# A change to a kernel

A Trainium2 kernel in raw Bass. Each change is traced through the code before it is run; then its result is given, and at the end why.

## The inputs

The reference program's inputs, by name, type and shape:

~~~text
x: float32 [3125, 128]
src: int32 [53125]
dst: int32 [53125]
edge_type_8: int32 [53125]
edge_weight: float32 [53125]
L1_gnn_W1: float32 [128, 256]
L1_gnn_asrc1: float32 [4, 64]
L1_gnn_adst1: float32 [4, 64]
L1_gnn_b1: float32 [64]
L1_gnn_g1: float32 [64]
L1_gnn_be1: float32 [64]
L1_gnn_W2: float32 [64, 256]
L1_gnn_asrc2: float32 [4, 64]
L1_gnn_adst2: float32 [4, 64]
L1_gnn_b2: float32 [64]
L1_gnn_g2: float32 [64]
L1_gnn_be2: float32 [64]
L1_gnn_Wo: float32 [64, 128]
L1_gnn_bo: float32 [128]
L2_gnn_W: float32 [8, 128, 128]
L2_gnn_W0: float32 [128, 128]
L3_gnn_Wq: float32 [128, 128]
L3_gnn_Wk: float32 [128, 128]
L3_gnn_Wv: float32 [128, 128]
L3_gnn_Wo: float32 [128, 128]
L3_gnn_bo: float32 [128]
L3_gnn_W1: float32 [128, 256]
L3_gnn_b1: float32 [256]
L3_gnn_W2: float32 [256, 128]
L3_gnn_b2: float32 [128]
L3_gnn_bn1_g: float32 [128]
L3_gnn_bn1_b: float32 [128]
L3_gnn_bn2_g: float32 [128]
L3_gnn_bn2_b: float32 [128]
~~~

## The kernel

This version passes the check below. Parts that the changes do not touch are left out, as marked.

~~~python
from contextlib import ExitStack, contextmanager
import numpy as np
import concourse.bass as bass
import concourse.mybir as mybir
P = 128
N = 3125
E = 53125
D = 128
NB = -(-N // P)
NP = NB * P
TAIL = N - (NB - 1) * P
CH = -(-E // P)
# ... lines 13 to 16 left out
SLOTS = -(-(-(-E // P) + NB + 1) // (G * Q)) * G * Q
# ... lines 18 to 23 left out
HEADS, HID = 4, 64
NREL = 8
XH, DH = 8, 16
DFF = 256
EPS = 1e-5
SLOPE = 0.2
BIG = 1e30
CAP = 18
# ... lines 32 to 38 left out
i32 = mybir.dt.int32
# ... lines 40 to 65 left out
    def __init__(self, nc, ctx, dram):
        self.nc, self.ctx, self.dram = nc, ctx, dram
        self.sems = []
    def sem(self, name):
        self.sems.append(self.nc.alloc_semaphore(name=name))
        return self.sems[-1]
    def recycle(self):
        self.nc.clear_and_free_semaphores(self.sems)
        self.sems = []
        self.nc.all_engine_barrier()
    def sb(self, ctx, name, shape, dt=f32):
        return ctx.enter_context(self.nc.sbuf_tensor(name, shape, dt))
    def banks(self, ctx, name, n, shape=(P, 512)):
        return [ctx.enter_context(self.nc.psum_tensor(f"{name}{i}", list(shape), f32)) for i in range(n)]
def chained(eng, sem, start=0):
    count = [start]
    def then(ins):
        count[0] = count[0] + 1
        ins.then_inc(sem, 1)
        eng.wait_ge(sem, count[0])
    return then
def load_constants(c):
    nc = c.nc
    made, loaded, zeroed = c.sem("made"), c.sem("x_loaded"), c.sem("x_zeroed")
    c.ident = c.sb(c.ctx, "ident", [P, P])
# ... lines 91 to 120 left out
        c.rows = c.sb(ctx, "rows", [P, CH, NF])
# ... lines 122 to 130 left out
SLOT_PARTS = 4
# ... lines 132 to 134 left out
    nc, dram = c.nc, c.dram
# ... lines 136 to 147 left out
        before = c.sb(ctx, "before", [P, P])
# ... lines 149 to 156 left out
        cleared, loaded, consts, step, totals, sums, ends_known, ends_turned, blocks, blocks_turned, row_known, listed = (
            c.sem(n) for n in ("cleared", "edges_loaded", "bin_consts", "bin_step", "bin_totals", "bin_sums", "ends_known",
                               "ends_turned", "blocks_known", "blocks_turned", "block_row_known", "blocks_listed"))
# ... lines 160 to 291 left out
        cleared, written, step, known, stored = (c.sem(f"order_{n}") for n in ("cleared", "written", "step", "known", "stored"))
        copied = c.sem("order_copied")
# ... lines 294 to 329 left out
    nc, places, rows, bin_f = c.nc, c.places, c.rows, c.bin_f
# ... lines 331 to 341 left out
        cleared, step, placed, empties, staged = (
            c.sem(n) for n in ("places_cleared", "place_step", "places_known", "empties_written", "rows_staged"))
# ... lines 344 to 414 left out
        loaded, turned, padded, copied = (c.sem(f"{name}_{n}") for n in ("places_loaded", "places_turned", "padded", "copied"))
# ... lines 416 to 464 left out
    _, blocks = c.nc.values_load_multi_w_load_instructions(
        c.block_of_slot[0:1, ds(n * G, G)], engines=(engine,), min_val=0, max_val=NB - 1,
        skip_runtime_bounds_check_because="binning clamps them to NB - 1")
# ... lines 468 to 477 left out
    for _ in range(3):
# ... lines 479 to 492 left out
def project(c, name, source, k, products, weights_ready=None):
    nc = c.nc
    TB, RB = 2, 6 - len(products) % 2
    with ExitStack() as ctx:
        xT = c.sb(ctx, f"{name}_T", [k, NP])
        pt = c.banks(ctx, f"{name}_pt", TB)
        pr = c.banks(ctx, f"{name}_pr", RB)
        turned, copied, done, out = (c.sem(f"{name}_{n}") for n in ("turned", "copied", "products", "out"))
# ... lines 501 to 536 left out
def spread(ap, n, parts=P):
    return ap.rearrange("(o n) -> o n", o=1).to_broadcast([parts, n])
# ... lines 539 to 543 left out
HALF = CAP // 2
# ... lines 545 to 549 left out
def width(b):
    return P if b < NB - 1 else TAIL
# ... lines 552 to 566 left out
        one = c.sb(ctx, "one_bf", [P, 1], bf16)
        total = c.sb(ctx, "cnt_total", [P, 2])
        ps = [ctx.enter_context(nc.psum_tensor(f"cnt_ps{i}", [P, 1024], f32)) for i in range(2)]
        pd, pt = c.banks(ctx, "deg_ps", 2)
        step, made, known, src_hot, dve_hot, act_hot, apart_known, used, as_int, digits, unpacked, degrees, totalled, checked = (
            c.sem(f"cnt_{n}") for n in ("step", "made", "known", "src_hot", "dve_hot", "act_hot", "apart_known", "used", "as_int",
                                        "digits", "unpacked", "degrees", "totalled", "checked"))
# ... lines 574 to 577 left out
        groups = [list(tiles_of(b))[h:h + HALF] for b in range(NB) for h in range(0, len(tiles_of(b)), HALF)]
# ... lines 579 to 728 left out
    loaded, turned, copied = (c.sem(f"cnt_{n}") for n in ("places_loaded", "places_turned", "copied"))
# ... lines 730 to 755 left out
        c_h, tmp = c.sb(ctx, "c_h", [P, NB]), c.sb(ctx, "hop_tmp", [P, NB])
# ... lines 757 to 760 left out
        step, summed, split = (c.sem(f"hop_{n}") for n in ("step", "summed", "split"))
# ... lines 762 to 839 left out
def propagate_by_edges(c):
    nc = c.nc
    table = nc.dram_tensor("hop_table", [NP, D], f32).ap()
    with ExitStack() as ctx:
# ... lines 844 to 846 left out
        rows = c.sb(ctx, "rows_hop", [P, Q, G, D])
# ... lines 848 to 851 left out
        staged, hot, summed, added, step, scaled, tabled = (
# ... lines 853 to 919 left out
def degrees_by_edges(c):
    nc = c.nc
    with ExitStack() as ctx:
        onehot = c.sb(ctx, "onehot_deg", [P, G, P])
        ps = c.banks(ctx, "degedge_ps", 1)[0]
        hot, summed, added = (c.sem(f"degedge_{n}") for n in ("hot", "summed", "added"))
        with every_engine(nc) as block:
# ... lines 927 to 934 left out
            def _(dve):
                nc.vector.memset(c.deg[:, :], 0.0).then_inc(added, 1)
                dve.wait_ge(added, 1)
                with dve.Fori(0, GROUPS) as n:
# ... lines 939 to 943 left out
                    for j in range(G):
                        dve.wait_ge(added, n * G + j + 1)
                        a = c.deg[:, ds(blks[j], 1)]
                        nc.vector.tensor_tensor(a, a, ps[:, j:j + 1], ALU.add).then_inc(added, 1)
                dve.wait_ge(added, SLOTS + 1)
                nc.vector.tensor_scalar(c.deg[:, :], c.deg[:, :], 1.0, None, ALU.max).then_inc(added, 1)
                dve.wait_ge(added, SLOTS + 2)
def count_and_choose(c):
# ... lines 952 to 954 left out
    c.general = c.sb(c.ctx, "general", [1, 1], i32)
    dense = ExitStack()
    counts = c.sb(dense, "counts", [P, NB, N], bf16)
    count_edges(c, counts)
    general = nc.values_load(c.general[0:1, 0:1], min_val=0, max_val=1)
    c.recycle()
    with nc.If(general == 0):
        propagate_dense(c, counts)
        dense.close()
        c.recycle()
# ... lines 965 to 972 stand in the diff
        norm_x(c, "hop_norm_e")
        c.recycle()
        with ExitStack() as ctx:
            load_slots(c, ctx, "gat_edge")
            gat_stack(c)
        c.recycle()
        with ExitStack() as ctx:
            load_slots(c, ctx, "edge")
            relate(c)
# ... lines 982 to 987 stand in the diff
F = HEADS * HID
FW = F + HEADS
RW = FW + HEADS
SPAN = P + 128
EVEN_TILES = NB * CAP
MASKS_AT = CAP - 1
SETS = [range(b, b + 4) for b in range(0, 20, 4)] + [range(20, 22), range(22, 24), range(24, 25)]
SET_DONE = {blocks[-1]: i for i, blocks in enumerate(SETS)}
assert [b for blocks in SETS for b in blocks] == list(range(NB))
class NormTiles:
    def __init__(self, c, ctx, name):
        m = max(len(blocks) for blocks in SETS)
# ... lines 1000 to 1005 stand in the diff
    for i, b in enumerate(blocks):
        last = v.bn_stats(t.stats[:, i, :], at(b))
    then(last)
    for i in range(m):
# ... lines 1010 to 1022 stand in the diff
class Tiles:
    def __init__(self, c, ctx, y):
        def sb(name, shape, dt=f32):
            return c.sb(ctx, f"t_{name}", shape, dt)
        M = HEADS * CAP
        self.src, self.rel = (sb(n, [P, SLOTS], i32) for n in ("src", "rel"))
        self.dst, self.wgt, self.last = (sb(n, [P, SLOTS]) for n in ("dst", "wgt", "last"))
        self.node = sb("node", [P, 1])
        self.rows = sb("rows", [P, RING_BLOCKS * CAP, RW])
        self.onehot = sb("onehot", [P, HOT_BLOCKS * CAP, P])
        self.dst_wide = sb("dst_wide", [P, 2, CAP * P], f16)
        self.turned = sb("turned", [P, 2, CAP * P], bf16)
        self.apart = sb("apart", [P, CAP * P], f16)
        self.own = sb("own", [P, NB, F + 2 * HEADS])
        self.hidden = y
# ... lines 1038 to 1047 left out
        self.wo, self.bo = sb("wo", [HID, D]), sb("bo", [P, D])
        self.w_rel, self.w_out = sb("w_rel", [D, NREL + 1, D]), sb("w_out", [D, D])
        self.turned_x, self.turned_all = sb("turned_x", [HID, 2, 4 * P]), sb("turned_all", [P, 4 * P])
# ... lines 1051 to 1053 left out
        weights = sb("weights", [P, 2 * (F + 2 * HEADS)])
        self.fresh = fresh[0:M, 0:NB * (SPAN + 1)].rearrange("p (b e) -> p b e", b=NB)
        self.kvq = fresh[:, :].bitcast(f32)[:, 0:8 * 3 * D].rearrange("p (s f) -> p s f", s=8)
        self.stage = stage
        flat = stage[:, :, :].rearrange("p s f -> p (s f)")
        self.spare = flat.bitcast(f16)
# ... lines 1060 to 1066 stand in the diff
        self.pr = c.banks(ctx, "t_product_ps", 2)
        self.iota = self.top_ps[:, 384:384 + P]
        self.weight = self.seen_ps[:, 432:432 + CAP * HEADS].rearrange("p (t h) -> p t h", h=HEADS)
    def query(self, b):
# ... lines 1071 to 1082 left out
class Enter:
    def __init__(self, c, t, table):
# ... lines 1085 to 1088 left out
        at, wide = 4 * F, SLOT_PARTS * P
# ... lines 1090 to 1093 left out
        flat = t.rows[:, MASKS_AT:, :].rearrange("p s f -> p (s f)").bitcast(f16)
# ... lines 1095 to 1101 left out
            c.sem(f"enter_{n}") for n in ("weights", "others", "prepared", "cleared", "loaded", "local", "rowed", "following", "tiles_turned", "tiles_copied",
                                          "windows", "step", "spread", "numbered", "turned", "copied", "products", "out", "tabled", "known"))
# ... lines 1104 to 1118 left out
        for tile, at in ((self.this, EDGE0), (self.prior, EDGE0 - 1)):
# ... lines 1120 to 1138 left out
        for i, blocks in enumerate(SETS):
# ... lines 1140 to 1153 left out
        c, t, blocks = self.c, self.t, SETS[i]
# ... lines 1155 to 1201 left out
        then = chained(dve, self.step)
# ... lines 1203 to 1240 left out
    lo, m = blocks[0], len(blocks)
    return queue.dma_start(table[lo * P:(lo + m) * P, :].rearrange("(b p) f -> p b f", p=P), t.own[:, lo:lo + m, 0:FW])
class IntoLayer:
    def __init__(self, c, t, table):
        self.c, self.t, self.table = c, t, table
        self.turned, self.copied, self.done, self.out, self.tabled, self.known, self.step = (
            c.sem(f"into2_{n}") for n in ("turned", "copied", "products", "out", "tabled", "known", "step"))
    def pe(self, pe, layer, i):
        c, t, blocks = self.c, self.t, SETS[i]
        pe.wait_ge(layer.normed, i + 1)
        if i:
            pe.wait_ge(self.copied, i)
        for j, b in enumerate(blocks):
            last = c.nc.tensor.transpose(t.pt[0:HID, j * P:(j + 1) * P], t.hidden[:, b, 0:HID], c.ident[:, :])
        last.then_inc(self.turned, 1)
        pe.wait_ge(self.copied, i + 1)
        for j, b in enumerate(blocks):
            if b >= 2:
                pe.wait_ge(self.out, b - 1)
            c.nc.tensor.matmul(t.pr[b % 2][:, 0:F + 2 * HEADS], t.turned_x[0:HID, i % 2, j * P:(j + 1) * P], t.w[1], start=True, stop=True).then_inc(self.done, 1)
    def act(self, act, layer, i):
        c, t, blocks = self.c, self.t, SETS[i]
        m = len(blocks) * P
        act.wait_ge(self.turned, i + 1)
        if i >= 2:
            act.wait_ge(self.done, SETS[i - 2][-1] + 1)
        c.nc.scalar.activation(t.turned_x[0:HID, i % 2, 0:m], t.pt[0:HID, 0:m], ACT.Relu).then_inc(self.copied, 1)
        for b in blocks:
            act.wait_ge(self.done, b + 1)
            c.nc.scalar.copy(t.own[:, b, :], t.pr[b % 2][:, 0:F + 2 * HEADS]).then_inc(self.out, 1)
        act.wait_ge(self.out, blocks[-1] + 1)
        store_set(act, self.table, t, blocks).then_inc(self.tabled, 16)
# ... lines 1273 to 1276 left out
    def dve(self, dve, layer, i):
        dve.wait_ge(self.out, SETS[i][-1] + 1)
        then = chained(dve, self.step, 4 * i)
        parts_of_scores(self.c, then, self.t, SETS[i]).then_inc(self.known, 1)
        dve.wait_ge(self.known, i + 1)
class IntoRelations:
    def __init__(self, c, t, table):
        self.c, self.t, self.table = c, t, table
        self.early, self.late = 0, 0
        self.turned, self.copied, self.done, self.added, self.normed, self.step, self.x_turned, self.x_copied, self.x_done, self.x_out = (
            c.sem(f"into_rel_{n}") for n in ("turned", "copied", "products", "added", "normed", "step", "x_turned", "x_copied", "x_products", "x_out"))
        self.tabled = [c.sem(f"into_rel_tabled{q}") for q in range(3)]
    def pe(self, pe, layer, i):
        c, t, blocks = self.c, self.t, SETS[i]
        pe.wait_ge(layer.normed, i + 1)
        if i:
            pe.wait_ge(self.added, i)
        if self.late:
            pe.wait_ge(self.x_copied, self.late)
        for j, b in enumerate(blocks):
            last = c.nc.tensor.transpose(t.pt[0:HID, j * P:(j + 1) * P], t.hidden[:, b, 0:HID], c.ident[:, :])
        last.then_inc(self.turned, 1)
        pe.wait_ge(self.copied, i + 1)
        for j, b in enumerate(blocks):
            last = c.nc.tensor.matmul(t.pt[:, j * P:(j + 1) * P], t.turned_x[:, i % 2, j * P:(j + 1) * P], t.wo[:, :], start=True, stop=True)
        last.then_inc(self.done, 1)
        self.early += 1
    def pe_late(self, pe, i):
        c, t, blocks = self.c, self.t, SETS[i]
# ... lines 1306 to 1320 left out
    def act(self, act, layer, i):
        c, t, m = self.c, self.t, len(SETS[i]) * P
        act.wait_ge(self.turned, i + 1)
        if i >= 2:
            act.wait_ge(self.done, i - 1)
        c.nc.scalar.activation(t.turned_x[:, i % 2, 0:m], t.pt[0:HID, 0:m], ACT.Relu).then_inc(self.copied, 1)
    def act_late(self, act, i):
        c, t, blocks = self.c, self.t, SETS[i]
# ... lines 1329 to 1333 left out
        rows = self.table.rearrange("(r n) f -> n r f", r=NREL)
# ... lines 1335 to 1344 left out
    def dve(self, dve, layer, i):
        c, t, blocks, v = self.c, self.t, SETS[i], self.c.nc.vector
        lo, m = blocks[0], len(blocks)
        x = c.x[:, lo:lo + m, :]
        dve.wait_ge(self.done, i + 1)
        v.tensor_tensor(x, x, t.pt[:, 0:m * P].rearrange("p (b f) -> p b f", f=D), ALU.add).then_inc(self.added, 1)
        dve.wait_ge(self.added, i + 1)
        then = chained(dve, self.step, NORM_STEPS * i)
        norm_set(c, then, t.norm, blocks, lambda b: c.x[:, b, :]).then_inc(self.normed, 1)
        dve.wait_ge(self.normed, i + 1)
# ... lines 1355 to 1366 left out
    for lo in range(0, len(ks), 6):
        m = min(6, len(ks) - lo)
        last = v.tensor_tensor(t.onehot[:, hot_at(ks[lo]):hot_at(ks[lo]) + m, :], t.iota.rearrange("p (o d) -> p o d", o=1).to_broadcast([P, m, P]),
                               t.dst[:, ks[lo]:ks[lo] + m].rearrange("p (j o) -> p j o", o=1).to_broadcast([P, m, P]), ALU.is_equal)
    return last
class TurnedHots:
    def __init__(self, c, name):
        self.wide, self.apart_made, self.turned_made, self.looked = (c.sem(f"{name}_{n}") for n in ("wide", "apart", "turned", "looked"))
    def sp(self, sp, row, earlier=None):
        t = self.t
        if earlier is not None:
            sp.wait_ge(earlier.turned_made, NB)
        for b in range(NB):
            if b >= 2:
                sp.wait_ge(self.turned_made, b - 1)
            at, n = EDGE0 + b * CAP * P, len(tiles_of(b)) * P
            sp.dma_start(t.dst_wide[:, b % 2, 0:n], row[at:at + n].rearrange("(o e) -> o e", o=1).to_broadcast([P, n])).then_inc(self.wide, 16)
            sp.wait_ge(self.wide, 16 * (b + 1))
# ... lines 1385 to 1394 left out
class Layer(TurnedHots):
    def __init__(self, c, t, number, table, tabled, known, after):
        self.c, self.t, self.table, self.after = c, t, table, after
        self.number, self.tabled, self.scores_known = number, tabled, known
        name = f"layer{number + 1}"
        super().__init__(c, name)
        (self.step, self.hot, self.kept, self.laid, self.raised, self.lifted, self.viewed, self.lg,
         self.weighed, self.exped, self.ready, self.summed, self.own_logit, self.own_exped, self.own_ready, self.freed, self.normed) = (
            c.sem(f"{name}_{n}") for n in ("step", "hot", "kept", "laid", "raised", "lifted", "viewed", "logits",
                                           "weighed", "exped", "ready", "summed", "own_logit", "own_exped", "own_ready", "freed", "normed"))
        self.gathered = [c.sem(f"{name}_gathered{q}") for q in range(RING_BLOCKS)]
# ... lines 1406 to 1504 left out
    def dve(self, dve):
# ... lines 1506 to 1524 left out
        def weigh(b):
# ... lines 1526 to 1528 left out
            both, now, logit = t.es[:, b % 2, :, 1:n + 1, :], t.scores[:, :, 0:n, :], t.logit[:, b % 2, 0:n, :]
# ... lines 1530 to 1561 left out
        def norm(i):
            blocks = SETS[i]
            at = t.hidden[:, blocks[0]:blocks[-1] + 1, 0:HID]
# ... lines 1565 to 1589 left out
        norm(len(SETS) - 1)
        self.after.dve(dve, self, len(SETS) - 2)
        self.after.dve(dve, self, len(SETS) - 1)
# ... lines 1593 to 1606 stand in the diff
            pe.wait_ge(self.loaded, 48)
        else:
            pe.wait_ge(self.copied, i)
        pe.wait_ge(layer.normed, i + 1)
        for j, b in enumerate(blocks):
            last = c.nc.tensor.transpose(t.pt[:, j * P:(j + 1) * P], c.x[:, b, :], c.ident[:, :])
        last.then_inc(self.turned, 1)
        pe.wait_ge(self.copied, i + 1)
        for j, b in enumerate(blocks):
            if b >= 2:
                pe.wait_ge(self.out, b - 1)
            c.nc.tensor.matmul(t.pr[b % 2][:, 0:3 * D], t.turned_all[:, j * P:(j + 1) * P], t.w_kvq, start=True, stop=True).then_inc(self.done, 1)
    def act(self, act, layer, i):
# ... lines 1620 to 1622 left out
        if i:
            act.wait_ge(self.done, blocks[0])
        c.nc.scalar.copy(t.turned_all[:, 0:m], t.pt[:, 0:m]).then_inc(self.copied, 1)
        half = blocks[0] // 4 % 2
        for b in blocks:
            if b >= 8 and b % 4 == 0:
                act.wait_ge(self.tabled[half], 16 * self.stored[half])
# ... lines 1630 to 1633 left out
        lo, m = blocks[0], len(blocks)
        act.dma_start(self.table[lo * P:(lo + m) * P, :].rearrange("(b p) f -> p b f", p=P), t.kvq[:, lo % 8:lo % 8 + m, 0:2 * D]).then_inc(self.tabled[half], 16)
        self.stored[half] += 1
    def dve(self, dve, layer, i):
        c, t, blocks, v = self.c, self.t, SETS[i], self.c.nc.vector
        lo, m = blocks[0], len(blocks)
        query = t.kvq[:, lo % 8:lo % 8 + m, 2 * D:]
        parts = [t.own[:, lo:lo + m, :].bitcast(bf16)[:, :, n * D:(n + 1) * D] for n in range(3)]
        dve.wait_ge(self.out, blocks[-1] + 1)
        then = chained(dve, self.step, 3 * i)
        then(v.tensor_copy(parts[0], query))
        then(v.tensor_tensor(query, query, parts[0], ALU.subtract))
        then(v.tensor_copy(parts[1], query))
        v.tensor_tensor(parts[2], query, parts[1], ALU.subtract).then_inc(self.split, 1)
class Relations:
    def __init__(self, c, t, table, tabled, after):
        self.c, self.t, self.table, self.tabled, self.after = c, t, table, tabled, after
        self.step, self.hot, self.summed, self.freed, self.normed = (c.sem(f"relations_{n}") for n in ("step", "hot", "summed", "freed", "normed"))
        self.gathered = [c.sem(f"relations_gathered{q}") for q in range(RING_BLOCKS)]
# ... lines 1653 to 1662 left out
    def act(self, act):
        for i in range(len(SETS)):
            self.after.act(act, self, i)
    def pe(self, pe):
        c, t = self.c, self.t
        for b in range(NB):
            if b - 1 in SET_DONE:
                self.after.pe(pe, self, SET_DONE[b - 1])
            ks = tiles_of(b)
            if b >= 2:
                pe.wait_ge(self.freed, b - 1)
            pe.wait_ge(self.hot, b + 1)
            pe.wait_ge(self.gathered[b % RING_BLOCKS], arrived(b))
            for n, k in enumerate(ks):
                c.nc.tensor.matmul(t.pa[b % 2][:, 0:D], t.onehot[:, hot_at(k), :], t.rows[:, slot(k), 0:D], start=(n == 0), stop=(n == len(ks) - 1)).then_inc(self.summed, 1)
        self.after.pe(pe, self, len(SETS) - 1)
    def dve(self, dve):
# ... lines 1680 to 1687 left out
        def close(b):
            dve.wait_ge(self.summed, tiles_of(b)[-1] + 1)
            total = t.own[:, b, 0:D]
            v.tensor_tensor(total, total, t.pa[b % 2][:, 0:D], ALU.add).then_inc(self.freed, 1)
            dve.wait_ge(self.freed, b + 1)
            then(v.scalar_tensor_tensor(c.x[:, b, :], total, t.rdeg[:, b:b + 1], c.x[:, b, :], ALU.mult, ALU.add))
            if b in SET_DONE:
                norm_set(c, then, t.norm, SETS[SET_DONE[b]], lambda n: c.x[:, n, :]).then_inc(self.normed, 1)
                dve.wait_ge(self.normed, SET_DONE[b] + 1)
        make_hots(0)
        for b in range(NB):
            if b + 1 < NB:
                make_hots(b + 1)
            if b - 1 in SET_DONE:
                self.after.dve(dve, self, SET_DONE[b - 1])
# ... lines 1703 to 1736 stand in the diff
QUADS = [sum(len(quads_of(n)) for n in range(b)) for b in range(NB + 1)]
class Cross(TurnedHots):
    def __init__(self, c, t, table, tabled, split, after):
        self.c, self.t, self.table, self.tabled, self.split, self.after = c, t, table, tabled, split, after
        super().__init__(c, "cross")
        self.step, self.hot, self.viewed, self.reduced, self.clipped, self.exped, self.ready, self.summed, self.freed = (
            c.sem(f"cross_{n}") for n in ("step", "hot", "viewed", "reduced", "clipped", "exped", "ready", "summed", "freed"))
        self.gathered = [c.sem(f"cross_gathered{q}") for q in range(RING_BLOCKS)]
        self.looked_ps = [t.es_ps, t.seen_ps]
# ... lines 1746 to 1749 left out
    def pool(self, pool):
        c, t = self.c, self.t
        for half, tabled in enumerate(self.tabled):
            pool.wait_ge(tabled, 16 * sum(blocks[0] // 4 % 2 == half for blocks in SETS))
# ... lines 1754 to 1803 left out
    def dve(self, dve):
# ... lines 1805 to 1810 left out
        def rows_of(b, tiles, lo, hi):
            at = slot(b * CAP)
# ... lines 1813 to 1837 left out
        def messages(b):
            dve.wait_ge(self.exped, b + 1)
            for tiles in quads_of(b):
                m = len(tiles)
                at = rows_of(b, tiles, D, 2 * D).rearrange("p t (h f) -> p t h f", h=XH)
                weight = self.weight(b)[:, tiles[0]:tiles[-1] + 1, :].rearrange("p t (h o) -> p t h o", o=1).to_broadcast([P, m, XH, DH])
                v.tensor_tensor(at, at, weight, ALU.mult).then_inc(self.ready, 1)
        def close(b):
# ... lines 1846 to 1849 left out
            v.tensor_tensor(t.hidden[:, b, :].rearrange("p (h f) -> p h f", h=XH), acc[:, 0:D].rearrange("p (h f) -> p h f", h=XH),
                            t.rz[:, :].rearrange("p (h o) -> p h o", o=1).to_broadcast([P, XH, DH]), ALU.mult).then_inc(self.freed, 1)
# ... lines 1852 to 1865 left out
def layers_by_blocks(c, y):
    nc = c.nc
    tables = [nc.dram_tensor(f"gat_table{i + 1}", [NP, FW], f32).ap() for i in range(2)]
    rel_table = nc.dram_tensor("rel_table_b", [NREL * NP, D], f32).ap()
    kv_table = nc.dram_tensor("kv_table_b", [NP, 2 * D], f32).ap()
    with ExitStack() as ctx:
        t = Tiles(c, ctx, y)
        enter = Enter(c, t, tables[0])
# ... lines 1874 to 1880 stand in the diff
            @block.sync
            def _(sp):
                enter.sp(sp)
                first.sp(sp, enter.row)
# ... lines 1885 to 1890 stand in the diff
                pool.wait_ge(enter.tiles_copied, 1)
                first.pool(pool, enter.spread)
                second.pool(pool)
# ... lines 1894 to 1896 left out
            def _(act):
                enter.act(act)
                act.wait_ge(enter.numbered, 1)
                first.act(act)
# ... lines 1901 to 1906 stand in the diff
                first.pe(pe)
# ... lines 1908 to 1913 stand in the diff
                dve.wait_ge(enter.spread, 16 * HEADS)
                dve.wait_ge(enter.numbered, 1)
                first.dve(dve)
# ... lines 1917 to 1922 stand in the diff
    with every_engine(nc) as block:
        @block.sync
        def _(sp):
            sp.dma_start(out[0:(NB - 1) * P, :].rearrange("(b p) f -> p b f", p=P), y[:, 0:NB - 1, :]).then_inc(stored, 16)
            sp.dma_start(out[(NB - 1) * P:N, :], y[0:TAIL, NB - 1, :]).then_inc(stored, 16)
            sp.wait_ge(stored, 32)
def sum_pass(c, name, table, index, acc):
    nc = c.nc
    with ExitStack() as ctx:
# ... lines 1932 to 1935 left out
        staged, hot, summed, added = (c.sem(f"{name}_{n}") for n in ("staged", "hot", "summed", "added"))
# ... lines 1937 to 1978 left out
def attend(c, name, source, k, w_in, asrc_in, adst_in, bias_in, g_in, b_in, hidden):
    nc = c.nc
    F = HEADS * HID
# ... lines 1982 to 1984 left out
    with ExitStack() as ctx:
# ... lines 1986 to 1991 left out
        with ExitStack() as wctx:
            w = c.sb(wctx, f"{name}_w", [k, F + 2 * HEADS])
            a = c.sb(wctx, f"{name}_a", [k, 2, F])
            loaded, step = c.sem(f"{name}_w_loaded"), c.sem(f"{name}_w_step")
# ... lines 1996 to 2017 left out
        with ExitStack() as fctx:
            rden = c.sb(fctx, f"{name}_rden", [P, NB, HEADS])
            sq = c.sb(fctx, f"{name}_sq", [P, NB, HID])
            mean, var = (c.sb(fctx, f"{name}_{n}", [P, NB]) for n in ("mean", "var"))
# ... lines 2022 to 2038 left out
def attention_maxima(c, name, h_table, s_table, acc, es_node, top, ed_max, es_edge):
    nc = c.nc
    with ExitStack() as ctx:
# ... lines 2042 to 2048 left out
        pt = c.banks(ctx, f"{name}_turn_a", Q)
# ... lines 2050 to 2053 left out
        with every_engine(nc) as block:
# ... lines 2055 to 2066 left out
            def _(act):
# ... lines 2068 to 2070 left out
                with act.Fori(0, ITERS) as i:
                    for q in range(Q):
                        n = i * Q + q
                        act.wait_ge(turned, n + 1)
                        nc.scalar.activation(outside[:, q, :, :], pt[q][:, :].rearrange("p (j e) -> p j e", j=G), ACT.Identity,
                                             bias=minus[:, :], scale=BIG).then_inc(masked, 1)
# ... lines 2077 to 2131 left out
def attention_sums(c, name, h_table, acc, es_node, ed_max, es_edge):
    nc = c.nc
    F = HEADS * HID
# ... lines 2135 to 2308 left out
def relate(c):
    nc, d = c.nc, c.dram
    table = nc.dram_tensor("rel_table", [NREL * NP, D], f32).ap()
    with ExitStack() as ctx:
        acc = c.sb(ctx, "rel_acc", [P, NB, D])
        with ExitStack() as wctx:
# ... lines 2315 to 2317 left out
            R = 4
# ... lines 2319 to 2340 left out
def transform(c):
    nc, d = c.nc, c.dram
    table = nc.dram_tensor("kv_table", [NP, 2 * D], f32).ap()
# ... lines 2344 to 2514 left out
def batch_norm(c, name, y, bias, gain, shift):
    nc = c.nc
    with ExitStack() as ctx:
        sq = c.sb(ctx, f"{name}_sq", [P, NB, D])
        mean, var, rstd, tmp = (c.sb(ctx, f"{name}_{n}", [P, D]) for n in ("mean", "var", "rstd", "tmp"))
# ... lines 2520 to 2553 left out
def mlp(c, name, y, w1, b1, w2, out):
    nc = c.nc
    A = DFF // P
    with ExitStack() as ctx:
        yT = c.sb(ctx, f"{name}_yT", [P, NP])
        hT = c.sb(ctx, f"{name}_hT", [P, A, NP])
        pt = c.banks(ctx, f"{name}_mlp_pt", 2)
        ph = c.banks(ctx, f"{name}_mlp_ph", 3)
        po = c.banks(ctx, f"{name}_mlp_po", 3)
        turned, copied, first, relu, second, summed = (c.sem(f"{name}_mlp_{n}") for n in ("turned", "copied", "first", "relu", "second", "summed"))
        chunks = [(b, min(4, NB - b)) for b in range(0, NB, 4)]
        with every_engine(nc) as block:
            @block.tensor
            def _(pe):
# ... lines 2568 to 2580 left out
                for b in range(NB):
# ... lines 2582 to 2586 left out
                    last.then_inc(second, 1)
            @block.scalar
            def _(act):
                for n, (b0, m) in enumerate(chunks):
                    act.wait_ge(turned, n + 1)
                    nc.scalar.copy(yT[:, b0 * P:(b0 + m) * P], pt[n % 2][:, 0:m * P]).then_inc(copied, 1)
                for n, (b0, m) in enumerate(chunks):
                    for a in range(A):
                        k = n * A + a
                        act.wait_ge(first, k + 1)
                        nc.scalar.activation(hT[:, a, b0 * P:(b0 + m) * P], ph[k % 3][:, 0:m * P], ACT.Relu, bias=b1[:, a:a + 1]).then_inc(relu, 1)
            @block.vector
            def _(dve):
                for b in range(NB):
                    dve.wait_ge(second, b + 1)
                    nc.vector.tensor_tensor(out[:, b, :], y[:, b, :], po[b % 3][:, 0:D], ALU.add).then_inc(summed, 1)
def build(nc, dram):
    with ExitStack() as ctx:
        c = Core(nc, ctx, dram)
# ... lines 2606 to 2612 stand in the diff
          'L3_gnn_Wo', 'L3_gnn_bo', 'L3_gnn_W1', 'L3_gnn_b1', 'L3_gnn_W2', 'L3_gnn_b2', 'L3_gnn_bn1_g',
          'L3_gnn_bn1_b', 'L3_gnn_bn2_g', 'L3_gnn_bn2_b']
def kernel(**inputs):
# ... lines 2616 to 2618 left out
    arrays, dram = {}, {}
    for name in INPUTS:
        a = np.ascontiguousarray(inputs[name])
        arrays[f"in_{name}"] = a
        dram[name] = nc.dram_tensor(f"in_{name}", a.shape, mybir.dt.from_np(a.dtype), kind="ExternalInput").ap()
    dram["out"] = nc.dram_tensor("out_0", (N, D), f32, kind="ExternalOutput").ap()
    build(nc, dram)
    return run(nc, [arrays], core_ids=[0]).results[0]["out_0"]
~~~

## The check

Each version is built for the chip and then run in the instruction-level simulator with its race detector on. The run must end, and the outputs must be finite and agree with the reference within bounds. A version can fail by a data race, a semaphore race, a deadlock, NaN or inf, wrong values, a read of memory that it has not written, or a refusal by the build. The simulator fills memory that was never written with NaN and refuses most reads of bytes that still belong to an earlier tile.

## Change 1, to the kernel above

~~~diff
--- before.py
+++ after.py
@@ -965,8 +965,6 @@
         with ExitStack() as ctx:
             y = c.sb(ctx, "y_fast", [P, NB, D])
             layers_by_blocks(c, y)
-            c.recycle()
-            finish(c, ctx, "fast", y)
         c.recycle()
     with nc.Else():
         propagate_by_edges(c)
@@ -982,6 +980,7 @@
             c.recycle()
             transform(c)
         c.recycle()
+        store(c, c.x)
 EDGE0 = 65
 RING_BLOCKS = 3
 HOT_BLOCKS = 2
@@ -1000,6 +999,14 @@
         self.stats = c.sb(ctx, f"{name}_stats", [P, m, 6])
         self.both = c.sb(ctx, f"{name}_both", [P, m, 2])
         self.var, self.half, self.root, self.tmp = (c.sb(ctx, f"{name}_{n}", [P, m]) for n in ("var", "half", "root", "tmp"))
+def inverse_root(v, then, var, half, root, tmp):
+    v.tensor_scalar(half, var, -0.5, None, ALU.mult)
+    then(v.tensor_scalar(tmp.bitcast(i32), var.bitcast(i32), 1, None, ALU.arith_shift_right))
+    then(v.tensor_scalar(root.bitcast(i32), tmp.bitcast(i32), -1.0, float(0x5F3759DF), ALU.mult, ALU.add))
+    for _ in range(3):
+        then(v.tensor_tensor(tmp, root, root, ALU.mult))
+        then(v.tensor_tensor(tmp, tmp, half, ALU.mult))
+        then(v.scalar_tensor_tensor(root, tmp, 1.5, root, ALU.add, ALU.mult))
 def norm_set(c, then, t, blocks, at):
     v, m = c.nc.vector, len(blocks)
     var, half, root, tmp = (x[:, 0:m] for x in (t.var, t.half, t.root, t.tmp))
@@ -1010,13 +1017,7 @@
         last = v.bn_aggr(t.both[:, i, :], t.stats[:, i, :])
     then(last)
     then(v.tensor_scalar(var, t.both[:, 0:m, 1], EPS, None, ALU.add))
-    v.tensor_scalar(half, var, -0.5, None, ALU.mult)
-    then(v.tensor_scalar(tmp.bitcast(i32), var.bitcast(i32), 1, None, ALU.arith_shift_right))
-    then(v.tensor_scalar(root.bitcast(i32), tmp.bitcast(i32), -1.0, float(0x5F3759DF), ALU.mult, ALU.add))
-    for _ in range(3):
-        then(v.tensor_tensor(tmp, root, root, ALU.mult))
-        then(v.tensor_tensor(tmp, tmp, half, ALU.mult))
-        then(v.scalar_tensor_tensor(root, tmp, 1.5, root, ALU.add, ALU.mult))
+    inverse_root(v, then, var, half, root, tmp)
     for i, b in enumerate(blocks):
         last = v.tensor_scalar(at(b), at(b), t.both[:, i, 0:1], root[:, i:i + 1], ALU.subtract, ALU.mult)
     return last
@@ -1060,7 +1061,10 @@
         self.prod = flat[:, 0:8 * D].rearrange("p (q j f) -> p q j f", q=2, j=4)
         self.score = flat[:, 8 * D:8 * D + 2 * CAP * XH].rearrange("p (q j h) -> p q j h", q=2, j=CAP)
         self.w = [weights[0:k, i * (F + 2 * HEADS):(i + 1) * (F + 2 * HEADS)] for i, k in enumerate((D, HID))]
-        self.w_kvq = weights[:, 0:3 * D]
+        self.w_kvq, self.last_shift = weights[:, 0:3 * D], weights[:, 3 * D:4 * D]
+        self.vectors = {n: weights[:, 4 * D + i:4 * D + i + 1] for i, n in enumerate(("bo", "bn1_g", "bn1_b", "bn2_g", "b2"))}
+        self.b1 = weights[:, 4 * D + 5:4 * D + 7]
+        self.sums = sb("sums", [P, len(SETS) * 6 + 16])
         self.es_ps, self.top_ps, self.seen_ps = c.banks(ctx, "t_small_ps", 3)
         self.pa = c.banks(ctx, "t_sum_ps", 2)
         self.pt = c.banks(ctx, "t_turn_ps", 1)[0]
@@ -1593,14 +1597,20 @@
 class IntoCross:
     def __init__(self, c, t, table):
         self.c, self.t, self.table = c, t, table
-        self.loaded, self.turned, self.copied, self.done, self.out, self.split, self.step = (
-            c.sem(f"into_x_{n}") for n in ("loaded", "turned", "copied", "products", "out", "split", "step"))
+        self.loaded, self.small, self.turned, self.copied, self.done, self.out, self.split, self.step = (
+            c.sem(f"into_x_{n}") for n in ("loaded", "small", "turned", "copied", "products", "out", "split", "step"))
         self.tabled = [c.sem(f"into_x_tabled{h}") for h in range(2)]
         self.stored = [0, 0]
     def sp(self, sp, earlier):
         sp.wait_ge(earlier.done, NB)
         for i, n in enumerate("kvq"):
             sp.dma_start(self.t.w_kvq[:, i * D:(i + 1) * D], self.c.dram[f"L3_gnn_W{n}"]).then_inc(self.loaded, 16)
+        d = self.c.dram
+        sp.dma_start(self.t.last_shift, spread(d["L3_gnn_bn2_b"], D)).then_inc(self.small, 16)
+        for n, tile in self.t.vectors.items():
+            sp.dma_start(tile, d[f"L3_gnn_{n}"].rearrange("(p o) -> p o", o=1)).then_inc(self.small, 16)
+        for a in range(2):
+            sp.dma_start(self.t.b1[:, a:a + 1], d["L3_gnn_b1"][a * P:(a + 1) * P].rearrange("(p o) -> p o", o=1)).then_inc(self.small, 16)
     def pe(self, pe, layer, i):
         c, t, blocks = self.c, self.t, SETS[i]
         if i == 0:
@@ -1703,34 +1713,196 @@
             close(b)
         self.after.dve(dve, self, len(SETS) - 1)
 class IntoSum:
-    def __init__(self, c, t):
-        self.c, self.t = c, t
-        self.turned, self.copied, self.done, self.added = (c.sem(f"into_sum_{n}") for n in ("turned", "copied", "products", "added"))
+    def __init__(self, c, t, small):
+        self.c, self.t, self.small = c, t, small
+        self.turned, self.copied, self.done, self.out, self.measured, self.shifted = (
+            c.sem(f"into_sum_{n}") for n in ("turned", "copied", "products", "out", "measured", "shifted"))
+        self.y = t.hidden[:, :, :].rearrange("p b f -> p (b f)")
+    def nodes(self, i):
+        return slice(SETS[i][0] * P, SETS[i][-1] * P + width(SETS[i][-1]))
     def pe(self, pe, layer, i):
         c, t, blocks = self.c, self.t, SETS[i]
+        n = self.nodes(i).stop - self.nodes(i).start
         pe.wait_ge(layer.freed, blocks[-1] + 1)
         if i:
             pe.wait_ge(self.copied, i)
         for j, b in enumerate(blocks):
             last = c.nc.tensor.transpose(t.pt[:, j * P:(j + 1) * P], t.hidden[:, b, :], c.ident[:, :])
         last.then_inc(self.turned, 1)
+        if i >= 2:
+            pe.wait_ge(self.out, i - 1)
+        for j, b in enumerate(blocks):
+            w = width(b)
+            c.nc.tensor.matmul(t.pr[i % 2][:, j * P:j * P + w], c.x[0:w, b, :], c.ident[0:w, 0:w], start=(j == 0), stop=False)
         pe.wait_ge(self.copied, i + 1)
-        if i >= 2:
-            pe.wait_ge(self.added, i - 1)
-        for j, b in enumerate(blocks):
-            last = c.nc.tensor.matmul(t.pr[i % 2][:, j * P:(j + 1) * P], t.turned_all[:, j * P:(j + 1) * P], t.w_out[:, :], start=True, stop=True)
-        last.then_inc(self.done, 1)
+        c.nc.tensor.matmul(t.pr[i % 2][:, 0:n], t.w_out[:, :], t.turned_all[:, 0:n], start=False, stop=True).then_inc(self.done, 1)
     def act(self, act, layer, i):
         c, t, m = self.c, self.t, len(SETS[i]) * P
+        n = self.nodes(i).stop - self.nodes(i).start
         act.wait_ge(self.turned, i + 1)
         if i:
             act.wait_ge(self.done, i)
         c.nc.scalar.copy(t.turned_all[:, 0:m], t.pt[:, 0:m]).then_inc(self.copied, 1)
+        if i == 0:
+            act.wait_ge(self.small, 16 * 8)
+        act.wait_ge(self.done, i + 1)
+        c.nc.scalar.activation(self.y[:, self.nodes(i)], t.pr[i % 2][:, 0:n], ACT.Identity, bias=t.vectors["bo"]).then_inc(self.out, 1)
     def dve(self, dve, layer, i):
-        c, t, blocks = self.c, self.t, SETS[i]
-        lo, m = blocks[0], len(blocks)
-        dve.wait_ge(self.done, i + 1)
-        c.nc.vector.tensor_tensor(t.hidden[:, lo:lo + m, :], t.pr[i % 2][:, 0:m * P].rearrange("p (b f) -> p b f", f=D), c.x[:, lo:lo + m, :], ALU.add).then_inc(self.added, 1)
+        c, t, blocks, v = self.c, self.t, SETS[i], self.c.nc.vector
+        x = c.x[:, blocks[0]:blocks[-1] + 1, :]
+        dve.wait_ge(self.out, i + 1)
+        v.bn_stats(t.sums[:, i * 6:(i + 1) * 6], self.y[:, self.nodes(i)]).then_inc(self.measured, 1)
+        if i == 0:
+            dve.wait_ge(self.small, 16 * 8)
+        v.tensor_tensor(x, x, t.last_shift.rearrange("p (o f) -> p o f", o=1).to_broadcast([P, len(blocks), D]), ALU.add).then_inc(self.shifted, 1)
+CHUNKS = [range(b, min(b + 4, NB)) for b in range(0, NB, 4)]
+class Finish:
+    def __init__(self, c, t, into, tables_made):
+        self.c, self.t, self.into, self.tables_made = c, t, into, tables_made
+        (self.loaded, self.step, self.biased, self.bias_known, self.scaled, self.first, self.relu, self.second, self.added, self.measured,
+         self.centred, self.summed, self.stats, self.placed, self.normed, self.stored) = (
+            c.sem(f"finish_{n}") for n in ("loaded", "step", "biased", "bias_known", "scaled", "first", "relu", "second", "added", "measured",
+                                           "centred", "summed", "stats", "placed", "normed", "stored"))
+        flat = t.w_rel[:, :, :].rearrange("p r f -> p (r f)")
+        self.w1, self.w2 = flat[:, 0:DFF], flat[:, DFF:2 * DFF].rearrange("p (a f) -> p a f", a=2)
+        room = t.rows[:, :, :].rearrange("p s f -> p (s f)")
+        self.y1, self.z = room[:, 0:NP], room[:, NP:2 * NP]
+        self.h = room[:, 2 * NP:4 * NP].rearrange("p (a n) -> p a n", a=2)
+        at = 4 * NP
+        self.z_stats, self.x_stats = room[:, at:at + 6 * len(CHUNKS)], room[:, at + 64:at + 64 + 6 * NB].rearrange("p (b s) -> p b s", s=6)
+        self.both = room[:, at + 256:at + 256 + 2 * NB].rearrange("p (b s) -> p b s", s=2)
+        self.var, self.half, self.root, self.tmp, self.less = (room[:, at + 320 + 32 * i:at + 320 + 32 * i + NB] for i in range(5))
+        small = t.sums[:, len(SETS) * 6:]
+        self.mean_var, self.one, self.one_half, self.one_root, self.one_tmp, self.scale = (
+            small[:, 0:2], small[:, 2:3], small[:, 3:4], small[:, 4:5], small[:, 5:6], small[:, 6:7])
+        self.b1, self.bias2, self.mean_var2 = small[:, 7:9], small[:, 9:10], small[:, 10:12]
+        self.hidden_ps = [t.es_ps, t.top_ps, t.seen_ps, t.pa[0]]
+        self.out_ps = [t.pr[0], t.pr[1]]
+        self.last_ps = [t.pa[1], t.es_ps, t.top_ps, t.seen_ps, t.pa[0], t.pr[0], t.pr[1]]
+    def nodes(self, g):
+        return slice(CHUNKS[g][0] * P, CHUNKS[g][-1] * P + width(CHUNKS[g][-1]))
+    def block_ps(self, b):
+        return self.last_ps[b // 4][0:width(b), b % 4 * P:(b % 4 + 1) * P]
+    def sp(self, sp):
+        c, out = self.c, self.c.dram["out"]
+        for semaphore, count in self.tables_made:
+            sp.wait_ge(semaphore, count)
+        sp.dma_start(self.w1, c.dram["L3_gnn_W1"]).then_inc(self.loaded, 16)
+        sp.dma_start(self.w2, c.dram["L3_gnn_W2"].rearrange("(a p) f -> p a f", p=P)).then_inc(self.loaded, 16)
+        for g, blocks in enumerate(CHUNKS):
+            sp.wait_ge(self.normed, blocks[-1] + 1)
+            lo, m = blocks[0] * P, len(blocks)
+            if width(blocks[-1]) == P:
+                sp.dma_start(out[lo:lo + m * P, :].rearrange("(b p) f -> p b f", p=P), c.x[:, blocks[0]:blocks[-1] + 1, :]).then_inc(self.stored, 16)
+            else:
+                sp.dma_start(out[lo:N, :], c.x[0:TAIL, blocks[0], :]).then_inc(self.stored, 16)
+        sp.wait_ge(self.stored, 16 * len(CHUNKS))
+    def pe(self, pe):
+        c, t = self.c, self.t
+        pe.wait_ge(self.loaded, 32)
+        pe.wait_ge(self.into.small, 16 * 8)
+        pe.wait_ge(self.into.copied, len(SETS))
+        for a in range(2):
+            last = c.nc.tensor.matmul(t.pt[:, a:a + 1], self.w1[:, a * P:(a + 1) * P], t.vectors["bn1_b"], start=True, stop=True)
+        last.then_inc(self.biased, 1)
+        def first(g):
+            n = self.nodes(g)
+            pe.wait_ge(self.scaled, g + 1)
+            for a in range(2):
+                k = 2 * g + a
+                if k >= 4:
+                    pe.wait_ge(self.relu, k - 3)
+                c.nc.tensor.matmul(self.hidden_ps[k % 4][:, 0:n.stop - n.start], self.w1[:, a * P:(a + 1) * P], self.y1[:, n], start=True, stop=True).then_inc(self.first, 1)
+        def second(g):
+            n = self.nodes(g)
+            pe.wait_ge(self.relu, 2 * g + 2)
+            if g >= 2:
+                pe.wait_ge(self.added, g - 1)
+            for a in range(2):
+                last = c.nc.tensor.matmul(self.out_ps[g % 2][:, 0:n.stop - n.start], self.w2[:, a, :], self.h[:, a, n], start=(a == 0), stop=(a == 1))
+            last.then_inc(self.second, 1)
+        first(0)
+        for g in range(1, len(CHUNKS)):
+            first(g)
+            second(g - 1)
+        second(len(CHUNKS) - 1)
+        pe.wait_ge(self.into.shifted, len(SETS))
+        pe.wait_ge(self.relu, 2 * len(CHUNKS))
+        for g, blocks in enumerate(CHUNKS):
+            if g == 5:
+                pe.wait_ge(self.added, len(CHUNKS))
+            for b in blocks:
+                w = width(b)
+                c.nc.tensor.matmul(self.block_ps(b), c.ident[0:w, 0:w], c.x[0:w, b, :], start=(b == blocks[0]), stop=False)
+        for g, blocks in enumerate(CHUNKS):
+            pe.wait_ge(self.centred, g + 1)
+            for b in blocks:
+                w = width(b)
+                last = c.nc.tensor.matmul(self.block_ps(b), self.z[:, b * P:b * P + w], c.ident[:, :], start=False, stop=(b == blocks[-1]))
+            last.then_inc(self.summed, 1)
+    def act(self, act):
+        c = self.c
+        act.wait_ge(self.bias_known, 1)
+        for g in range(len(CHUNKS)):
+            n = self.nodes(g)
+            for a in range(2):
+                k = 2 * g + a
+                act.wait_ge(self.first, k + 1)
+                c.nc.scalar.activation(self.h[:, a, n], self.hidden_ps[k % 4][:, 0:n.stop - n.start], ACT.Relu, bias=self.b1[:, a:a + 1]).then_inc(self.relu, 1)
+        act.wait_ge(self.placed, 1)
+        for b in range(16):
+            c.nc.scalar.activation(c.x[:, b, :], self.block_ps(b), ACT.Identity, bias=self.less[:, b:b + 1], scale=self.root[:, b:b + 1]).then_inc(self.normed, 1)
+    def dve(self, dve):
+        c, t, v = self.c, self.t, self.c.nc.vector
+        then = chained(dve, self.step)
+        dve.wait_ge(self.into.measured, len(SETS))
+        then(v.bn_aggr(self.mean_var, t.sums[:, 0:len(SETS) * 6]))
+        then(v.tensor_scalar(self.one, self.mean_var[:, 1:2], EPS, None, ALU.add))
+        inverse_root(v, then, self.one, self.one_half, self.one_root, self.one_tmp)
+        then(v.tensor_tensor(self.scale, self.one_root, t.vectors["bn1_g"], ALU.mult))
+        for g in range(len(CHUNKS)):
+            n = self.nodes(g)
+            v.tensor_scalar(self.y1[:, n], self.into.y[:, n], self.mean_var[:, 0:1], self.scale, ALU.subtract, ALU.mult).then_inc(self.scaled, 1)
+            if g == 0:
+                dve.wait_ge(self.biased, 1)
+                v.tensor_tensor(self.b1, t.b1, t.pt[:, 0:2], ALU.add).then_inc(self.bias_known, 1)
+                then(v.tensor_tensor(self.bias2, t.vectors["b2"], t.vectors["bn1_b"], ALU.add))
+        dve.wait_ge(self.scaled, len(CHUNKS))
+        for g in range(len(CHUNKS)):
+            n = self.nodes(g)
+            dve.wait_ge(self.second, g + 1)
+            v.scalar_tensor_tensor(self.z[:, n], self.out_ps[g % 2][:, 0:n.stop - n.start], self.bias2, self.y1[:, n], ALU.add, ALU.add).then_inc(self.added, 1)
+            dve.wait_ge(self.added, g + 1)
+            v.bn_stats(self.z_stats[:, 6 * g:6 * g + 6], self.z[:, n]).then_inc(self.measured, 1)
+        dve.wait_ge(self.measured, len(CHUNKS))
+        then(v.bn_aggr(self.mean_var2, self.z_stats))
+        then(v.tensor_scalar(self.one, self.mean_var2[:, 1:2], EPS, None, ALU.add))
+        inverse_root(v, then, self.one, self.one_half, self.one_root, self.one_tmp)
+        then(v.tensor_tensor(self.scale, self.one_root, t.vectors["bn2_g"], ALU.mult))
+        for g in range(len(CHUNKS)):
+            n = self.nodes(g)
+            v.tensor_scalar(self.z[:, n], self.z[:, n], self.mean_var2[:, 0:1], self.scale, ALU.subtract, ALU.mult).then_inc(self.centred, 1)
+        def measure(groups):
+            lo, hi = CHUNKS[groups[0]][0], CHUNKS[groups[-1]][-1] + 1
+            for g in groups:
+                dve.wait_ge(self.summed, g + 1)
+                for b in CHUNKS[g]:
+                    last = v.bn_stats(self.x_stats[0:width(b), b, :], self.block_ps(b))
+            last.then_inc(self.stats, 1)
+            dve.wait_ge(self.stats, 1 if lo == 0 else 2)
+            for b in range(lo, hi):
+                last = v.bn_aggr(self.both[0:width(b), b, :], self.x_stats[0:width(b), b, :])
+            then(last)
+            then(v.tensor_scalar(self.var[:, lo:hi], self.both[:, lo:hi, 1], EPS, None, ALU.add))
+            inverse_root(v, then, self.var[:, lo:hi], self.half[:, lo:hi], self.root[:, lo:hi], self.tmp[:, lo:hi])
+        then(v.memset(self.both[:, NB - 1, :], 1.0))
+        measure(range(0, 4))
+        v.scalar_tensor_tensor(self.less[:, 0:16], self.both[:, 0:16, 0], -1.0, self.root[:, 0:16], ALU.mult, ALU.mult).then_inc(self.placed, 1)
+        measure(range(4, 7))
+        dve.wait_ge(self.normed, 16)
+        for b in range(16, NB):
+            w = width(b)
+            v.tensor_scalar(c.x[0:w, b, :], self.block_ps(b), self.both[0:w, b, 0:1], self.root[0:w, b:b + 1], ALU.subtract, ALU.mult).then_inc(self.normed, 1)
 def quads_of(b):
     n = len(tiles_of(b))
     return [range(lo, min(lo + 4, n)) for lo in range(0, n, 4)]
@@ -1874,7 +2046,9 @@
         between, leave = IntoLayer(c, t, tables[1]), IntoRelations(c, t, rel_table)
         first = Layer(c, t, 0, tables[0], enter.tabled, (enter.known, 1), between)
         second = Layer(c, t, 1, tables[1], between.tabled, (between.known, len(SETS)), leave)
-        into_cross, into_sum = IntoCross(c, t, kv_table), IntoSum(c, t)
+        into_cross = IntoCross(c, t, kv_table)
+        into_sum = IntoSum(c, t, into_cross.small)
+        last = Finish(c, t, into_sum, [(leave.x_done, 3 * NB)])
         relations = Relations(c, t, rel_table, leave.tabled, into_cross)
         cross = Cross(c, t, kv_table, into_cross.tabled, into_cross.split, into_sum)
         with every_engine(nc) as block:
@@ -1885,6 +2059,7 @@
                 into_cross.sp(sp, between)
                 second.sp(sp, enter.row, first)
                 cross.sp(sp, enter.row, second)
+                last.sp(sp)
             @block.gpsimd
             def _(pool):
                 enter.pool(pool)
@@ -1901,6 +2076,7 @@
                 second.act(act)
                 relations.act(act)
                 cross.act(act)
+                last.act(act)
             @block.tensor
             def _(pe):
                 enter.pe(pe)
@@ -1908,6 +2084,7 @@
                 second.pe(pe)
                 relations.pe(pe)
                 cross.pe(pe)
+                last.pe(pe)
             @block.vector
             def _(dve):
                 enter.dve(dve)
@@ -1917,6 +2094,7 @@
                 second.dve(dve)
                 relations.dve(dve)
                 cross.dve(dve)
+                last.dve(dve)
 def store(c, y):
     nc, out = c.nc, c.dram["out"]
     stored = c.sem("stored")
@@ -2606,7 +2784,6 @@
         load_constants(c)
         bin_edges(c)
         count_and_choose(c)
-        store(c, c.x)
 INPUTS = ['x', 'src', 'dst', 'edge_type_8', 'edge_weight', 'L1_gnn_W1', 'L1_gnn_asrc1', 'L1_gnn_adst1', 'L1_gnn_b1',
           'L1_gnn_g1', 'L1_gnn_be1', 'L1_gnn_W2', 'L1_gnn_asrc2', 'L1_gnn_adst2', 'L1_gnn_b2', 'L1_gnn_g2',
           'L1_gnn_be2', 'L1_gnn_Wo', 'L1_gnn_bo', 'L2_gnn_W', 'L2_gnn_W0', 'L3_gnn_Wq', 'L3_gnn_Wk', 'L3_gnn_Wv',
~~~

### Trace

1. Hunks in the diff's order.
- `count_and_choose`: `recycle`/`finish` leave the If branch; `store(c, c.x)` moves into the Else.
- `inverse_root` is factored out of `norm_set`.
- `Tiles`: `last_shift`, `vectors` and `b1` are columns of `weights`; `sums` is new.
- `IntoCross`: semaphore `small`, eight small DMAs.
- `IntoSum`: output turned (features on partitions), with x, W_o and bias; `out`, `measured`, `shifted`.
- `Finish`: new; `rows`, `w_rel`, `sums`, all small PSUM banks, `c.x`, `out`.
- `layers_by_blocks` wires `last`; `build` loses its `store`.

2. Output coverage. The fast branch stores from `last.sp`, the Else from `store(c, c.x)`, which stands at the Else's indent after its `recycle`. The chunks are six of 4 blocks and one `range(24,25)`. TAIL = 3125-3072 = 53; the last store takes `c.x[0:TAIL, 24, :]`. Every row is stored once in either branch.

3. `inverse_root` carries the same lines in the same order, and `then` is passed in. In `Finish` its operands are [P,1] or [P,16]/[P,9] fp32 slices that bitcast as before. `half` has no wait of its own, but is read three chained instructions later on a FIFO engine.

4. `weights` is 2*264 = 528 wide. `last_shift` takes 384..511, the vectors 512..516, `b1` 517..518. These lie over `t.w[1]` (264..527, partitions 0..63). Could a load overwrite weights still in use? `sp.wait_ge(earlier.done, NB)` precedes all eight DMAs, and `done` rises on the last readers, the 25 `IntoLayer` matmuls. Count: 1+5+2 = 8, so 16*8 = 128, the full total, is the value waited for. ACT and DVE wait at i == 0, PE in `Finish.pe`.

5. `sums` is 8*6+16 = 64 floats, 256 bytes. The whole SBUF total cannot be formed, as `fresh` and `stage` are left out; growth is small.

6. `IntoSum.pe`, i=0: four matmuls `c.x[0:w,b,:]` (K=128, M=128) by identity, giving x turned, into `pr[0]` columns 0, 128, 256, 384. `start=(j == 0)` clears the bank's bits once; the Trainium skill's PSUM page says a matmul without `first_mm` overwrites where the bit is clear and adds where it is set. So j=1..3 overwrite, and the 512-wide W_o matmul adds. i=7: K=53, N=53, n=53, `pr[1]`. Is the bank free? `pe.wait_ge(self.out, i - 1)` at i=2 wants 1, set 0's activation; at i=7 it wants 6, set 5's. For i=0,1 the earlier printed users were `IntoCross` products, which DVE saw through `out` before raising the layer's `freed`.

7. Does ACT writing `y[:, nodes(i)]` over `hidden` overwrite blocks not yet transposed? The node slice of set i lies within the columns of its own blocks. ACT waits `done >= i+1`, behind that set's transposes on PE, whose matmuls complete in program order. Set 5 is blocks 20,21: 2560..2815; only its own data goes.

8. Deadlock question: ACT now blocks on `done` inside `after.act`. PE goes turned, x matmuls, wait copied i+1, done, all inside one call, and ACT raises copied before waiting done. PE's only extra wait is `out >= i-1`, raised two calls before. DVE's new wait on `out` needs that same ACT call, which its former wait on `done` already needed through `copied`. No cycle.

9. `dve` in `IntoSum`: `bn_stats` takes at most 512 columns and writes six at 6i. The shift of x follows `out >= i+1`, after PE has read that x. No printed line of `Cross` reads `c.x`.

10. `Finish` room: `rows` is 54*264 = 14256 floats. y1, z and h take 12800; z_stats 42 of 64; x_stats 64..213; both 256..305; the five tiles end at 12800+320+128+25 = 13273. No overlap. DVE's first write into it follows `into.measured >= 8`, hence the last W_o matmul, hence all of Cross's sums and gathers. Columns 3125..3199 of y1, z and h are never written; no `nodes` slice goes past 3125 and `z` reads use `b*P+w`, so they are not read.

11. `w_rel`: w1 at 0..255, w2 at 256..511 of 1152. SP waits `leave.x_done >= 75`. The incrementing lines are left out; nine 128-wide products need three banks' worth per block, which agrees with 3*NB. No printed line contradicts it.

12. First pass banks: k%4 over es, top, seen, pa0. At k=4 the wait is relu 1, at k=13 relu 10, the reader of k=9: the same bank. `top_ps` holds `iota`, but `first(0)` waits `scaled`, after `cross.dve`. pt: PE waits `into.copied` 8 before the bias matmul. DVE waits `biased` after scaling g=0; PE raises it before waiting `scaled`. `b1` then holds W1ᵀ·bn1_b + b1, and `bias2` holds b2 + bn1_b, which is what dropping the shift from y1 requires.

13. `second(g)`: relu 2g+2, and `added >= g-1` frees `out_ps[g%2]`; g=6 wants 5, chunk 4's. DVE waits `second` g+1; PE has no wait on later DVE work. `measured` reaches 7 before `bn_aggr`. Batches of 512 and 53 or fewer columns carry their counts in the six values; the Trainium skill does not say more, so a small doubt on numbers stays.

14. Last pass: banks pa1, es, top, seen, pa0, pr0, pr1. Relu 14 frees the hidden banks, and at g == 5 `added` 7 frees pr. x goes in through `ident[0:w,0:w]`, start on the first block of each bank; z is turned later with start False and adds. For block 24, M=53 in both matmuls, in its own bank. PE reads x after `shifted` 8.

15. `measure`: summed 4, then 25 blocks of statistics over both calls; `stats` 1 and 2. Block 24 fills only partitions 0..52 of `both`; would the `[:, 16:25]` variance read unwritten partitions? `then(v.memset(self.both[:, NB - 1, :], 1.0))` covers all 128 first. ACT reads four banks while DVE measures the other three, so no bank collision.

16. `normed` has two incrementers. DVE waits `normed >= 16` before its first increment, so ACT makes 1..16 and DVE 17..25; SP's 4, 8, ..., 24, 25 each have one meaning. ACT's overwrite of `c.x` follows `placed`, after summed 4, behind every x matmul. `less` and `root[0:16]` are not touched by the second `measure`, which writes 16..24.

17. Semaphores: printed classes of this scope total about 145 with Enter's twenty, below the 256 on the core, of which some are reserved.

18. Weighing: no certain fault appears. The riskiest new access is ACT's in-place write of `y` over `hidden`, closed by `act.wait_ge(self.done, i + 1)`; next comes the `w_rel` reuse, resting on an unseen count that is consistent. The forecast is a pass.

Verdict before the run: it passes the check (chance of passing: 81 in 100).

### Result

The version passed the check. It also gave the right result on a Trainium2 chip.

## Why change 1 passed

A near version produced NaN or inf:

~~~text
NonfiniteError: t_rows has 21 nan elements, 1.8229166666666667%
~~~

From that version to this one:

~~~diff
--- before.py
+++ after.py
@@ -1896,4 +1896,5 @@
             then(v.tensor_scalar(self.var[:, lo:hi], self.both[:, lo:hi, 1], EPS, None, ALU.add))
             inverse_root(v, then, self.var[:, lo:hi], self.half[:, lo:hi], self.root[:, lo:hi], self.tmp[:, lo:hi])
+        then(v.memset(self.both[:, NB - 1, :], 1.0))
         measure(range(0, 4))
         v.scalar_tensor_tensor(self.less[:, 0:16], self.both[:, 0:16, 0], -1.0, self.root[:, 0:16], ALU.mult, ALU.mult).then_inc(self.placed, 1)
~~~

The easiest place to break is the tail block in `measure(range(4, 7))`. For b = 24, `width(b)` is 53, so `bn_aggr` writes `self.both[0:width(b), b, :]` on partitions 0 to 52 only. The next instruction reads `self.both[:, lo:hi, 1]` with lo = 16 and hi = 25 on all 128 partitions.

`then(v.memset(self.both[:, NB - 1, :], 1.0))` fills both columns of block 24 first, and its chained wait orders it before `bn_aggr`. The spare partitions then carry variance 1.0 through `inverse_root`.

The near version lacks only that line. Its message fits: 21 is 1.8229166666666667% of 1152, which is 128 × 9, the shape of that [P, 9] operand. `both`, `var`, `half`, `root` and `tmp` are all slices of `t.rows`. The instruction is likely the `tensor_scalar` that adds `EPS`, or one in `inverse_root`; the message does not name it. Up to 75 partitions lack a fresh value.

The rule comes from the code and the message: a full-partition read of a tile that reuses old storage needs a fresh value in every partition where the old value can be, or can become in the arithmetic, NaN or inf. The final `tensor_scalar` reads only `0:w`, so harm on a chip without the memset is unlikely (not run).

The trace in hindsight. Step 15 decided it: it asked whether the [:, 16:25] variance reads unwritten partitions and closed that with the memset, which the near version's NaN confirms.

Step 13 is false in "Batches of 512 and 53 or fewer columns": the seven chunks of z are six of 512 and one of exactly 53, while the sets of y also include two of 256.

Its doubt about combining unequal batches in `bn_aggr` is settled by the passing check and the right result on the chip. Step 11 rested on left-out `x_done` lines, and the last sentence about banks in step 6 covers printed users only; the pass found no fault in either. The other numbers recount, the semaphore total at 144 against "about 145".

To carry over. When a ragged last block fills only some partitions of a statistics tile that reuses old storage, check that a later full-partition read finds every partition written, even where the spare results are never stored.
